# Cross-attention, causal random-feature attention and quantised feed-forward over 1024 tokens

A Trainium2 kernel in raw Bass, and a series of changes to it. Each change is traced through the code, then its result is given.

The kernel handles 1024 tokens as eight groups of 128: it normalises `x`, attends over 257 context rows with a maximum-shifted softmax, runs masked random-feature attention over eight head pairs, and ends with a feed-forward whose activations are rounded to an integer grid. Five engine programs stand in one block, each with its own loops over groups, pairs or steps. High and low parts are split so that each product formed through `three` takes three matmuls, and the PSUM tensors `b0` to `b7` are reused from phase to phase. Loads come from the sync and scalar queues, each on its own semaphore or on one that is waited for at the full total issued so far. Every hand-over between engines is a counted semaphore, and the vector engine also waits on its own steps through `link` and `settle`.

## The inputs

The reference program's inputs, by name, type and shape:

~~~text
x: float32 [32, 32, 256]
ctx_1024: float32 [32, 257, 256]
L0_xattn_Wq: float32 [256, 256]
L0_xattn_bq: float32 [256]
L0_xattn_Wk: float32 [256, 256]
L0_xattn_bk: float32 [256]
L0_xattn_Wv: float32 [256, 256]
L0_xattn_bv: float32 [256]
L0_attn_Wq: float32 [256, 1024]
L0_attn_Wk: float32 [256, 1024]
L0_attn_Wv: float32 [256, 1024]
L0_attn_Wo: float32 [1024, 256]
L0_attn_W_feat: float32 [64, 128]
L0_ffn_w1: float32 [1024, 256]
L0_ffn_w2: float32 [256, 1024]
~~~

## The kernel

This version passes the check below. Parts that the changes do not touch are left out, as marked.

~~~python
from contextlib import ExitStack
import concourse.bass as bass
import numpy as np
from concourse import mybir
F32 = mybir.dt.float32
F32R = mybir.dt.float32r
BF16 = mybir.dt.bfloat16
ALU = mybir.AluOpType
ACT = mybir.ActivationFunctionType
AX = mybir.AxisListType
P = 128
B, T, D = 32, 32, 256
L = 257
NG = B * T // P
BG = P // T
PT = 2 * T
DC = D // P
H, HD, NF = 16, 64, 128
E = H * HD
HALF_E = E // 2
PAIRS = H // 2
STEPS = 2 * PAIRS
HALF = NG // 2
TOK = HALF * P
VW = HD + 1
HID = 4 * D
HC = HID // P
LN_EPS, DEN_EPS, Q_EPS = 1e-5, 1e-6, 1e-5
ROUND = 12582912.0
CB = 3
def build(nc, x, ctx, ctxT, xWq, bq, xWk, bk, xWvT, bv, aWq, aWk, aWv, aWo, Wf, w1T, w2T,
          ident_d, mask_d, seq_d, out):
    with ExitStack() as stack:
        def sem(name):
            return stack.enter_context(nc.semaphore(name))
        def bank(name, shape, dt=F32):
            return stack.enter_context(nc.psum_tensor(name, shape, dt))
# ... lines 38 to 40 left out
            def __init__(self, at):
                self.at = at
            def take(self, name, shape, dt=F32):
                t = nc.alloc_sbuf_tensor_at(name, shape, dt, offset=self.at)
                self.at += (int(np.prod(shape[1:])) * size[dt] + 31) // 32 * 32
                return t
# ... lines 47 to 52 left out
        w2q = keep.take("w2q", [P, HC, D], BF16)
        ident = keep.take("ident", [P, P])
        identb = keep.take("identb", [P, P], BF16)
        mask = keep.take("mask", [P, PT])
# ... lines 57 to 72 left out
        rden = keep.take("rden", [P, 2, 2 * HALF])
        bqk = keep.take("bqk", [P, 4, DC])
        v_aug = Region(keep.at)
        keep_v = v_aug
# ... lines 77 to 102 left out
        xwq = z.take("xwq", [P, DC, D])
        xwk = z.take("xwk", [P, DC, D])
        xwv = z.take("xwv", [P, DC, D])
        bvb = z.take("bvb", [P, D])
# ... lines 107 to 143 left out
        def load_last(eng, b, g0, g1):
            eng.dma_start(cl[T * b:T * (b + 1), g0:g1, :], ctx[:, 2 * P, :].rearrange(
                "(g b) d -> b g d", b=BG)[b:b + 1, g0:g1].broadcast_to([T, g1 - g0, D])
                ).then_inc(ld_cl[(g0 + 1) // 2], 16)
        def qk_bank(j, m):
            return (b7, b6)[m][:, 0:D] if j < 2 else b7[:, m * D:(m + 1) * D]
        def proj_bank(s, t):
            return (b5, b7)[t] if s == 0 else (b0, b1)[t][:]
        ld_x = [sem(f"ld_x{i}") for i in range(3)]
        ld_cl = [sem(f"ld_cl{i}") for i in range(3)]
        ld_m, ld_bq, ld_bk, ld_ident, ld_bv = (sem(n) for n in ("ld_m", "ld_bq", "ld_bk", "ld_ident", "ld_bv"))
        ld_c, ld_wv, ld_xwv, ld_w1, ld_w2, ld_qk, ld_wo = (
            sem(n) for n in ("ld_consts", "ld_wv", "ld_xwv", "ld_w1", "ld_w2",
# ... lines 157 to 174 left out
        sc_mm, sc_bias, sc_exp = sem("sc_mm"), sem("sc_bias"), sem("sc_exp")
        pT_mm, pT_cp = sem("pT_mm"), sem("pT_cp")
        av_mm, av_cp, avT_mm, avT_h, avT_l = (sem(n) for n in ("av_mm", "av_cp", "avT_mm", "avT_h", "avT_l"))
        wv_mm, x1_cp = sem("wv_mm"), sem("x1_cp")
        nT_mm, nT_h, nT_l = sem("nT_mm"), sem("nT_h"), sem("nT_l")
        v_mm, v_cp = sem("v_mm"), sem("v_cp")
        w_split, wo_split = sem("w_split"), sem("wo_split")
        a_mm = sem("a_mm")
        x_h, x_l = sem("x_h"), sem("x_l")
        sq_f, sq_h, sq_l = sem("sq_f"), sem("sq_h"), sem("sq_l")
        f_mm, f_exp = sem("f_mm"), sem("f_exp")
        s_mm, s_mask = sem("s_mm"), sem("s_mask")
        n_mm, n_den, n_rden, n_y = (sem(n) for n in ("n_mm", "n_den", "n_rden", "n_y"))
        out_scale = [sem(f"out_scale{i}") for i in range(2)]
        yT_mm, yT_a, yT_d, o_mm, x2_cp = (sem(n) for n in ("yT_mm", "yT_a", "yT_d", "o_mm", "x2_cp"))
        a_scale, ar_r, aq_r, aqT_mm, aqT_cp = (sem(n) for n in ("a_scale", "ar_r", "aq_r", "aqT_mm", "aqT_cp"))
        h_mm, h_act, h_scale, hr_r, hq_r, hqT_mm, hqT_cp, f2_mm, fin_r = (
            sem(n) for n in ("h_mm", "h_act", "h_scale", "hr_r", "hq_r", "hqT_mm", "hqT_cp", "f2_mm", "fin_r"))
        block = stack.enter_context(nc.Block())
        @block.sync
        def _(sp):
            def load_ctx(g):
                if g >= CB:
                    sp.wait_ge(sc_mm, g - CB + 1)
                sp.dma_start(cT[g % CB][:], ctxT[:, BG * g:BG * (g + 1), :].rearrange(
                    "(c p) b k -> p c b k", p=P)).then_inc(ld_cT[g % CB], 16)
                if g >= CB:
                    sp.wait_ge(av_mm, g - CB + 1)
                sp.dma_start(cn[g % CB][:], ctx[BG * g:BG * (g + 1), 0:2 * P, :].rearrange(
                    "b (p c) d -> p b c d", c=2)).then_inc(ld_cn[g % CB], 16)
            def load_pair(p):
                for t, w in enumerate((aWq, aWk)):
                    sp.dma_start(wp_raw[:, t], w.rearrange("(c p) n -> p c n", p=P)[:, :, p * P:(p + 1) * P]
                                 ).then_inc(ld_qk, 16)
            def load_x(n, g0, g1):
                sp.dma_start(res[:, g0:g1, :], x.rearrange("(g p) d -> p g d", p=P)[:, g0:g1, :]).then_inc(ld_x[n], 16)
            load_x(0, 0, 2)
            sp.dma_start(xwk[:], xWk.rearrange("(c p) d -> p c d", p=P)).then_inc(ld_m, 16)
            load_x(1, 2, 4)
            load_ctx(0)
            sp.dma_start(cT[1][:], ctxT[:, BG:2 * BG, :].rearrange("(c p) b k -> p c b k", p=P)).then_inc(ld_cT[1], 16)
            load_x(2, 4, NG)
            sp.dma_start(cn[1][:], ctx[BG:2 * BG, 0:2 * P, :].rearrange("b (p c) d -> p b c d", c=2)
                         ).then_inc(ld_cn[1], 16)
            sp.dma_start(cT[2][:], ctxT[:, 2 * BG:3 * BG, :].rearrange("(c p) b k -> p c b k", p=P)
                         ).then_inc(ld_cT[2], 16)
            sp.dma_start(cn[2][:], ctx[2 * BG:3 * BG, 0:2 * P, :].rearrange("b (p c) d -> p b c d", c=2)
                         ).then_inc(ld_cn[2], 16)
            sp.dma_start(wv_raw[:], aWv.rearrange("(c p) n -> p c n", p=P)).then_inc(ld_wv, 16)
            for g in range(3, NG):
                if g == NG - 2:
                    load_pair(0)
                    sp.dma_start(mask[:], mask_d).then_inc(ld_c, 16)
                    sp.dma_start(feat[0:HD, :], Wf).then_inc(ld_c, 16)
                    sp.dma_start(feat[HD:P, :], Wf).then_inc(ld_c, 16)
                load_ctx(g)
                if g in (3, 4):
                    for b in range(BG):
                        load_last(sp, b, 2 * g - 4, 4 * g - 8)
            sp.wait_ge(av_cp, NG)
            sp.dma_start(w1_raw[:], w1T.rearrange("(c p) n -> p c n", p=P)).then_inc(ld_w1, 16)
            sp.dma_start(w2_raw[:], w2T.rearrange("(c p) n -> p c n", p=P)).then_inc(ld_w2, 16)
            sp.dma_start(wo[:], aWo.rearrange("(c p) n -> p c n", p=P)).then_inc(ld_wo, 16)
            for p in range(1, PAIRS):
                sp.wait_ge(w_split, p * 2)
                load_pair(p)
            outv = out.rearrange("(g p) d -> g p d", p=P)
            for g in range(NG):
                sp.wait_ge(fin_r, g + 1)
                sp.dma_start(outv[g], fin[g % 2][:]).then_inc(stored[g % 2], 16)
            for s in stored:
                sp.wait_ge(s, 16 * NG // 2)
        @block.gpsimd
        def _(pool):
            nc.gpsimd.memset(ones[:], 1.0).then_inc(setup_pool, 1)
            nc.gpsimd.memset(va[:, :, :, HD:VW], 1.0).then_inc(setup_pool, 1)
            def x_rstd(j):
                pool.wait_ge(ln_var[0], j + 1)
                nc.gpsimd.tensor_tensor(lnr[:, 0, 2 * j:2 * j + 2], lnv[:, 0, 2 * j:2 * j + 2],
                                        mh[:, 0:2], ALU.pow).then_inc(ln_rstd[0], 1)
            def add_bias(g):
                pool.wait_ge(ln_out[0], g + 1)
                if g == 0:
                    pool.wait_ge(ld_bv, 16)
                nc.gpsimd.tensor_tensor(res[:, g, :], res[:, g, :], bvb[:], ALU.add).then_inc(res_b, 1)
            def rstd(n, g):
                pool.wait_ge(ln_var[n], g + 1)
                nc.gpsimd.tensor_tensor(lnr[:, n, g:g + 1], lnv[:, n, g:g + 1], mh[:, 0:1],
                                        ALU.pow).then_inc(ln_rstd[n], 1)
# ... lines 264 to 276 left out
            def split_pair(p, waits):
                if waits is not None:
                    pool.wait_ge(a_mm, waits)
                pool.wait_ge(ld_qk, p * 32 + 32)
                nc.gpsimd.tensor_copy(wp_hi[:], wp_raw[:]).then_inc(w_split, 1)
                pool.wait_ge(w_split, p * 2 + 1)
                nc.gpsimd.tensor_tensor(wp_lo[:], wp_raw[:], wp_hi[:].bitcast(F32), ALU.subtract).then_inc(w_split, 1)
# ... lines 284 to 296 left out
            def squares_low(s):
                for t in range(2):
                    pool.wait_ge(sq_f, 2 * s + t + 1)
                    pool.wait_ge(sq_h, 2 * s + t + 1)
                    if s >= 2:
                        pool.wait_ge(f_mm, 4 * (s - 2) + 2 * t + 2)
                    nc.gpsimd.tensor_tensor(sq_lo[s % 2][t][:], sq[s % 2][t][:], sq_hi[s % 2][t][:].bitcast(F32),
                                            ALU.subtract).then_inc(sq_l, 1)
# ... lines 305 to 315 left out
            def split_wo(k):
                if k == 0:
                    pool.wait_ge(ld_wo, 16)
                at = slice(2 * k, 2 * k + 2)
                nc.gpsimd.tensor_copy(wo_hi[:, at], wo[:, at]).then_inc(wo_split, 1)
                pool.wait_ge(wo_split, 2 * k + 1)
                nc.gpsimd.tensor_tensor(wo_lo[:, at], wo[:, at], wo_hi[:, at].bitcast(F32),
                                        ALU.subtract).then_inc(wo_split, 1)
# ... lines 324 to 333 left out
            def round_a(g):
                pool.wait_ge(a_scale, g + 1)
                if g >= 1:
                    pool.wait_ge(aq_r, g)
                nc.gpsimd.tensor_scalar(xr3[:], xn3[:], qsc[:, 2, g:g + 1], ROUND, ALU.mult, ALU.add).then_inc(ar_r, 1)
            def round_h(g):
                pool.wait_ge(h_scale, g + 1)
                if g >= 1:
                    pool.wait_ge(hq_r, g)
                nc.gpsimd.tensor_scalar(hr[:], hid[g % 2][:], qsc[:, 6, g:g + 1], ROUND, ALU.mult,
                                        ALU.add).then_inc(hr_r, 1)
# ... lines 345 to 351 left out
        def _(act):
            def copy(dst, src):
                return nc.scalar.activation(dst, src, ACT.Copy)
            def xT(j):
                act.wait_ge(xT_mm, j + 1)
                if j >= 2:
                    act.wait_ge(qk_mm, 2 * j - 2)
                copy(xT_hi[:, :, (j % 2) * 2 * P:(j % 2 + 1) * 2 * P], b5.rearrange("p (c n) -> p c n", c=DC)
                     ).then_inc(xT_h, 1)
            def qk(j):
                at = (j % 2) * 2 * P
                for m in range(DC):
                    act.wait_ge(qk_mm, 2 * j + m + 1 if j < 2 else 2 * j + 2)
                    if j == 0 and m == 0:
                        act.wait_ge(u_cp, 1)
                    nc.scalar.activation(qkT[j // 2][:, m, at:at + 2 * P], qk_bank(j, m), ACT.Identity,
                                         bias=bqk[:, 2, m:m + 1]).then_inc(qk_cp, 1)
            def exp(g):
                act.wait_ge(sc_bias, g + 1)
                if g >= 2:
                    act.wait_ge(pT_mm, g - 1)
                    act.wait_ge(av_cp, g - 1)
                nc.scalar.activation(prob[g % 2][:, 0:L], b1[:, 0:L], ACT.Exp, bias=sm[:, 2, g:g + 1],
                                     accum_out=sm[:, 3, g:g + 1]).then_inc(sc_exp, 1)
            def pTc(g):
                act.wait_ge(pT_mm, g + 1)
                if g >= 1:
                    act.wait_ge(av_mm, g)
                copy(pT[:], b3[:, 0:2 * P]).then_inc(pT_cp, 1)
            def avT(g):
                act.wait_ge(avT_mm, g + 1)
                if g >= 1:
                    act.wait_ge(wv_mm, g)
                copy(avT_hi[:], b4[:, D:2 * D]).then_inc(avT_h, 1)
            def nT(g):
                act.wait_ge(nT_mm, g + 1)
                copy(nT_hi[:, :, g * P:(g + 1) * P], b3[:, D:2 * D]).then_inc(nT_h, 1)
            def vcopy(g, hh):
                act.wait_ge(v_mm, 2 * g + hh + 1)
                if g == 0:
                    act.wait_ge(setup_pool, 2)
                copy(va[:, g, hh * 8:hh * 8 + 8, 0:HD], (b2[:], b6)[hh].rearrange("p (h d) -> p h d", d=HD)
                     ).then_inc(v_cp, 1)
            def weight_sum(n, raw, junk_out, load):
                act.wait_ge(load, 16)
                nc.scalar.activation(junk_out, raw, ACT.Abs, accum_out=wsum[:, n:n + 1]).then_inc(w_sum, 1)
            def squares(s, *ts):
                for t in ts or (0, 1):
                    act.wait_ge(a_mm, s * 2 + 1 + t)
                    if s >= 2:
                        act.wait_ge(sq_l, 2 * (s - 2) + t + 1)
                        act.wait_ge(f_mm, 4 * (s - 2) + 2 * t + 2)
                    nc.scalar.activation(sq[s % 2][t][:], proj_bank(s, t), ACT.Square).then_inc(sq_f, 1)
                    nc.scalar.activation(sq_hi[s % 2][t][:], proj_bank(s, t), ACT.Square).then_inc(sq_h, 1)
            def split_wv(hh):
                if hh == 0:
                    act.wait_ge(ld_wv, 16)
                cols = slice(HALF_E * hh, HALF_E * (hh + 1))
                copy(wv_hi[:, :, cols], wv_raw[:, :, cols]).then_inc(wv_h, 1)
            act.dma_start(xwq[:], xWq.rearrange("(c p) d -> p c d", p=P)).then_inc(ld_m, 16)
            act.dma_start(bqk[:, 0, :], bq).then_inc(ld_bq, 16)
            act.dma_start(ident[:], ident_d).then_inc(ld_ident, 16)
            act.dma_start(bqk[:, 1, :], bk).then_inc(ld_bk, 16)
            act.dma_start(xwv[:], xWvT.rearrange("(c p) d -> p c d", p=P)).then_inc(ld_xwv, 16)
            for b in range(BG):
                load_last(act, b, 0, 2)
            act.dma_start(bvb[:], bv.rearrange("(a d) -> a d", a=1).broadcast_to([P, D])).then_inc(ld_bv, 16)
            act.wait_ge(m_mm, 1)
            copy(m_hi[:], b4.rearrange("p (c d) -> p c d", c=DC)).then_inc(m_h, 1)
            xT(0)
            qk(0)
            xT(1)
            for i in range(NG + 3):
                if i == NG + 1:
                    squares(0, 0)
                if 0 <= i - 1 < NG:
                    avT(i - 1)
                if 0 <= i - 2 < NG:
                    nT(i - 2)
                if i < NG:
                    exp(i)
                if i == 0:
                    qk(1)
                if 0 <= i - 3 < NG:
                    vcopy(i - 3, 0)
                if i < NG:
                    pTc(i)
                if i == 2:
                    split_wv(0)
                    split_wv(1)
                if i == 2 or i == 4:
                    xT((i + 2) // 2)
                if i == 3 or i == 5:
                    qk((i + 1) // 2)
                if i == NG + 1:
                    squares(0, 1)
                if 0 <= i - 3 < NG:
                    vcopy(i - 3, 1)
            def features(s):
                if s >= 2:
                    act.wait_ge(s_mm, s - 1)
                for t in range(2):
                    for a in range(2):
                        act.wait_ge(f_mm, 4 * s + 2 * t + a + 1)
                        nc.scalar.activation(phi[s % 2][t][a][:], (b2, b3)[a][:], ACT.Exp).then_inc(f_exp, 1)
            for i in range(1, STEPS + 1):
                if i < STEPS:
                    squares(i)
                features(i - 1)
                if i == 1:
                    weight_sum(0, w1_raw[:], w1q[:], ld_w1)
                if i == 2:
                    weight_sum(1, w2_raw[:], w2q[:], ld_w2)
            def yTc(g):
                if g >= 2:
                    act.wait_ge(o_mm, g - 1)
                for c in range(2):
                    act.wait_ge(yT_mm, 2 * g + c + 1)
                    copy(yT_hi[g % 2][:, 4 * c:4 * c + 4, :], (b0, b1)[c][:]).then_inc(yT_a, 1)
            def cast_a(g):
                act.wait_ge(ar_r, g + 1)
                if g >= 1:
                    act.wait_ge(aqT_mm, g)
                nc.scalar.activation(aq[:], xr3[:], ACT.Copy, bias=-ROUND).then_inc(aq_r, 1)
            def aqTc(g):
                act.wait_ge(aqT_mm, g + 1)
                if g >= 1:
                    act.wait_ge(h_mm, 2 * g)
                copy(aqT[:], b3[:].bitcast(BF16)[:, 0:D]).then_inc(aqT_cp, 1)
            def gelu(g):
                if g >= 2:
                    act.wait_ge(hr_r, g - 1)
                act.wait_ge(out_scale[0], g + 1)
                for c in range(2):
                    act.wait_ge(h_mm, 2 * g + c + 1)
                    nc.scalar.activation(hid[g % 2][:, 512 * c:512 * c + 512], b45[:, c, :], ACT.Gelu,
                                         scale=qsc[:, 3, g:g + 1]).then_inc(h_act, 1)
            def cast_h(g):
                act.wait_ge(hr_r, g + 1)
                if g >= 1:
                    act.wait_ge(hqT_mm, g)
                nc.scalar.activation(hq[:], hr[:], ACT.Copy, bias=-ROUND).then_inc(hq_r, 1)
            def hqTc(g):
                act.wait_ge(hqT_mm, g + 1)
                if g >= 1:
                    act.wait_ge(f2_mm, g)
                copy(hqT[:], b6.bitcast(BF16)).then_inc(hqT_cp, 1)
# ... lines 499 to 513 left out
        def _(dve):
            count = [0]
            def link(ins):
                count[0] += 1
                ins.then_inc(dve_step, 1)
                dve.wait_ge(dve_step, count[0])
            def mark(ins):
                count[0] += 1
                ins.then_inc(dve_step, 1)
            def settle():
                dve.wait_ge(dve_step, count[0])
# ... lines 525 to 533 left out
            def normalise(dst, n, g):
                dve.wait_ge(ln_rstd[n], g // 2 + 1 if n == 0 else g + 1)
                return nc.vector.tensor_scalar(dst, res[:, g, :], lnm[:, n, g, 0:1], lnr[:, n, g:g + 1],
                                               ALU.subtract, ALU.mult)
            def x_norm(g):
                if g >= HALF:
                    dve.wait_ge(xT_mm, (g - HALF) // 2 + 1)
                    dve.wait_ge(t_sum, g - HALF + 1)
                normalise(xn[:, g % HALF, :], 0, g).then_inc(ln_out[0], 1)
            def xT(j):
                dve.wait_ge(xT_h, j + 1)
                if j >= 2:
                    dve.wait_ge(qk_mm, 2 * j - 2)
                at = slice((j % 2) * 2 * P, (j % 2 + 1) * 2 * P)
                nc.vector.tensor_tensor(xT_lo[:, :, at], b5.rearrange("p (c n) -> p c n", c=DC),
                                        xT_hi[:, :, at].bitcast(F32), ALU.subtract).then_inc(xT_l, 1)
            def t_dot(g):
                dve.wait_ge(ln_out[0], g + 1)
                dve.wait_ge(xT_mm, g // 2 + 1)
                nc.vector.tensor_tensor_reduce(xn[:, g % HALF, :], xn[:, g % HALF, :], v1b[:, 0:D], 1.0, 0.0, ALU.mult,
                                               ALU.add, sm[:, 6, g:g + 1]).then_inc(t_sum, 1)
            def t_bias(j):
                t_dot(2 * j)
                t_dot(2 * j + 1)
                dve.wait_ge(t_sum, 2 * j + 2)
                link(nc.vector.tensor_scalar(sm[:, 5, 2 * j:2 * j + 2], sm[:, 6, 2 * j:2 * j + 2],
                                             v1b[:, D:D + 1], None, ALU.add))
            nc.vector.memset(mh[:], -0.5).then_inc(setup_dve, 1)
            nc.vector.memset(neg_half[:].bitcast(F32), -0.5).then_inc(setup_dve, 1)
            dve.wait_ge(ld_x[0], 16)
            stats(0, 0, 2)
            x_norm(0)
            x_norm(1)
            dve.wait_ge(ld_x[1], 16)
            stats(0, 2, 4)
            dve.wait_ge(m_h, 1)
            nc.vector.tensor_tensor(m_lo[:], b4.rearrange("p (c d) -> p c d", c=DC), m_hi[:].bitcast(F32),
                                    ALU.subtract).then_inc(m_l, 1)
            xT(0)
            x_norm(2)
            x_norm(3)
            dve.wait_ge(u_mm, 1)
            nc.vector.tensor_copy(bqk[:, 2, :], b2[:, 0:2 * DC].rearrange("p (c t) -> p c t", c=DC)[:, :, 0]
                                  ).then_inc(u_cp, 1)
            dve.wait_ge(v1_mm, 1)
            nc.vector.tensor_copy(v1b[:], b3[:, 0:D + 2]).then_inc(v1_cp, 1)
            dve.wait_ge(v1_cp, 1)
            t_bias(0)
            xT(1)
            def avT(g):
                dve.wait_ge(avT_h, g + 1)
                if g >= 1:
                    dve.wait_ge(wv_mm, g)
                nc.vector.tensor_tensor(avT_lo[:], b4[:, D:2 * D], avT_hi[:].bitcast(F32),
                                        ALU.subtract).then_inc(avT_l, 1)
            def softmax_bias(g):
                dve.wait_ge(sc_mm, g + 1)
                link(nc.vector.tensor_reduce(sm[:, 0, g:g + 1], b1[:, 0:L], AX.X, ALU.max))
                link(nc.vector.tensor_tensor(sm[:, 1, g:g + 1], sm[:, 0, g:g + 1], sm[:, 5, g:g + 1], ALU.add))
                nc.vector.tensor_tensor(sm[:, 2, g:g + 1], sm[:, 5, g:g + 1], sm[:, 1, g:g + 1],
                                        ALU.subtract).then_inc(sc_bias, 1)
            def avc(g):
                dve.wait_ge(av_mm, g + 1)
                if g >= 1:
                    dve.wait_ge(avT_mm, g)
                if g in (0, 2, 4):
                    dve.wait_ge(ld_cl[g // 2], 16 * BG)
                nc.vector.scalar_tensor_tensor(out=av[:], in0=cl[:, g, :], scalar=prob[g % 2][:, L - 1:L],
                                               in1=b4[:, 0:D], op0=ALU.mult, op1=ALU.add).then_inc(av_cp, 1)
            def x1(g):
                dve.wait_ge(wv_mm, g + 1)
                dve.wait_ge(res_b, g + 1)
                nc.vector.scalar_tensor_tensor(out=res[:, g, :], in0=b0[:, 0:D], scalar=sm[:, 4, g:g + 1],
                                               in1=res[:, g, :], op0=ALU.mult, op1=ALU.add).then_inc(x1_cp, 1)
            def x2_norm(g):
                if g >= 2:
                    dve.wait_ge(nT_mm, g - 1)
                normalise(xn2[g % 2][:], 1, g).then_inc(ln_out[1], 1)
            def nT(g):
                dve.wait_ge(nT_h, g + 1)
                nc.vector.tensor_tensor(nT_lo[:, :, g * P:(g + 1) * P], b3[:, D:2 * D].rearrange("p (c n) -> p c n", c=DC),
                                        nT_hi[:, :, g * P:(g + 1) * P].bitcast(F32), ALU.subtract).then_inc(nT_l, 1)
            def inverse_sum(g):
                dve.wait_ge(sc_exp, g + 1)
                mark(nc.vector.reciprocal(sm[:, 4, g:g + 1], sm[:, 3, g:g + 1]))
            def weight_scales():
                dve.wait_ge(w_bc, 1)
                nc.vector.tensor_scalar(wsum[:, 2:4], b5[:, 508:510], 1.0 / (D * HID), Q_EPS, ALU.mult,
                                        ALU.max).then_inc(w_scale, 1)
                dve.wait_ge(w_scale, 1)
                for at, half in ((4, 0.5), (6, -0.5)):
                    nc.vector.tensor_scalar(wsum[:, at:at + 2], wsum[:, 2:4], half, None, ALU.mult).then_inc(w_half, 1)
            def copies(s, *ts):
                for t in ts or (0, 1):
                    dve.wait_ge(sq_h, 2 * s + t + 1)
                    if s >= 2:
# ... lines 630 to 634 left out
            def split_features():
                link(nc.vector.tensor_copy(feat_hi[:], feat[:]))
                mark(nc.vector.tensor_tensor(feat_lo[:], feat[:], feat_hi[:].bitcast(F32), ALU.subtract))
            def split_wv_low(hh, c):
                dve.wait_ge(wv_h, hh + 1)
                cols = slice(HALF_E * hh, HALF_E * (hh + 1))
                nc.vector.tensor_tensor(wv_lo[:, c, cols], wv_raw[:, c, cols], wv_hi[:, c, cols].bitcast(F32),
                                        ALU.subtract).then_inc(wv_l, 1)
            for i in range(NG + 3):
# ... lines 644 to 660 left out
                if 0 <= i - 1 < NG:
# ... lines 662 to 665 left out
                    x2_norm(i - 1)
                if i == 2 or i == 4:
                    xT((i + 2) // 2)
                if i == 3 or i == 5:
                    t_bias((i + 1) // 2)
                if i < NG:
# ... lines 672 to 675 left out
                if i == 1:
                    x_norm(4)
                    x_norm(5)
                if i == 2:
                    split_wv_low(0, 0)
                    split_wv_low(0, 1)
                if i == 3:
                    x_norm(6)
                    x_norm(7)
                if i == 6:
                    nc.vector.tensor_copy(identb[:], ident[:]).then_inc(id_cp, 1)
                    dve.wait_ge(ld_c, 48)
                    split_features()
                if i == NG + 1:
                    copies(0, 1)
            def masked(s):
                dve.wait_ge(s_mm, s + 1)
                if s >= 2:
                    dve.wait_ge(n_mm, s - 1)
                nc.vector.tensor_tensor(
                    smk[s % 2][:], b45[:, s % 2, :].rearrange("p (g n) -> p g n", n=PT),
                    mask[:].rearrange("p (a n) -> p a n", a=1).broadcast_to([P, 2 * HALF, PT]),
                    ALU.mult).then_inc(s_mask, 1)
# ... lines 699 to 720 left out
            def yTc(g):
                if g >= 2:
                    dve.wait_ge(o_mm, g - 1)
                for c in range(2):
                    dve.wait_ge(yT_a, 2 * g + c + 1)
                    nc.vector.tensor_tensor(yT_lo[g % 2][:, 4 * c:4 * c + 4, :].rearrange("p c n -> p (c n)"),
                                            (b0, b1)[c][:], yT_hi[g % 2][:, 4 * c:4 * c + 4, :].bitcast(F32).rearrange(
                                                "p c n -> p (c n)"), ALU.subtract).then_inc(yT_d, 1)
# ... lines 729 to 734 left out
            def x2(g):
                dve.wait_ge(o_mm, g + 1)
                nc.vector.tensor_tensor(res[:, g, :], b2[:, 0:D], res[:, g, :], ALU.add).then_inc(x2_cp, 1)
                dve.wait_ge(x2_cp, g + 1)
                stats(2, g, g + 1)
            def scales(k, n, g, ready):
                link(nc.vector.tensor_scalar(qsc[:, k + 1, g:g + 1], qsc[:, k, g:g + 1], Q_EPS, 1.0 / 127.0,
                                             ALU.max, ALU.mult))
                nc.vector.reciprocal(qsc[:, k + 2, g:g + 1], qsc[:, k + 1, g:g + 1]).then_inc(ready, 1)
                nc.vector.tensor_scalar(qsc[:, k + 3, g:g + 1], qsc[:, k + 1, g:g + 1], wsum[:, 2 + n:3 + n],
                                        None, ALU.mult).then_inc(out_scale[n], 1)
            def quant_a(g):
                if g >= 1:
                    dve.wait_ge(ar_r, g)
                normalise(xn3[:], 2, g).then_inc(ln_out[2], 1)
                dve.wait_ge(ln_out[2], g + 1)
                link(nc.vector.tensor_reduce(qsc[:, 0, g:g + 1], xn3[:], AX.X, ALU.max, apply_absolute_value=True))
                scales(0, 0, g, a_scale)
            def quant_h(g):
                dve.wait_ge(h_act, 2 * g + 2)
                link(nc.vector.tensor_reduce(qsc[:, 4, g:g + 1], hid[g % 2][:], AX.X, ALU.max,
                                             apply_absolute_value=True))
                scales(4, 1, g, h_scale)
            def final(g):
                dve.wait_ge(f2_mm, g + 1)
                dve.wait_ge(out_scale[1], g + 1)
                if g >= 2:
                    dve.wait_ge(stored[g % 2], 16 * (g // 2))
                nc.vector.scalar_tensor_tensor(out=fin[g % 2][:], in0=b7[:, 0:D], scalar=qsc[:, 7, g:g + 1],
                                               in1=res[:, g, :], op0=ALU.mult, op1=ALU.add).then_inc(fin_r, 1)
            for i in range(NG + 4):
                if 0 <= i - 4 < NG:
                    final(i - 4)
                if 0 <= i - 2 < NG:
                    quant_h(i - 2)
                if i < NG:
                    x2(i)
                if i + 1 < NG:
                    yTc(i + 1)
                if i < NG:
                    quant_a(i)
        @block.tensor
        def _(pe):
            def three(acc, l_hi, l_lo, r_hi, r_lo, first, last):
                pe.matmul(acc, l_hi, r_lo, start=first, stop=False)
                pe.matmul(acc, l_lo, r_hi, start=False, stop=False)
                return pe.matmul(acc, l_hi, r_hi, start=False, stop=last)
            def warm(n):
                for _ in range(n):
                    pe.matmul(b1[:, 0:P], ones[:], ones[:], start=True, stop=True)
            pe.wait_ge(setup_pool, 1)
            warm(20)
            pe.wait_ge(ld_m, 32)
            for m in range(DC):
                for c in range(DC):
                    mm = pe.matmul(b4[:, m * D:(m + 1) * D], xwq[:, c, m * P:(m + 1) * P], xwk[:, c, :],
                                   start=(c == 0), stop=(c == DC - 1))
            mm.then_inc(m_mm, 1)
            def bias_u():
                pe.wait_ge(ld_bq, 16)
                for m in range(DC):
                    for c in range(DC):
                        mm = pe.matmul(b2[:, 2 * m:2 * m + 2], xwk[:, c, m * P:(m + 1) * P],
                                       bqk[:, 0, c:c + 1].broadcast_to([P, 2]), start=(c == 0), stop=(c == DC - 1))
                mm.then_inc(u_mm, 1)
            def bias_v1():
                pe.wait_ge(ld_bk, 16)
                for c in range(DC):
                    pe.matmul(b3[:, 0:D], bqk[:, 1, c:c + 1].broadcast_to([P, P]), xwq[:, c, :],
                              start=(c == 0), stop=(c == DC - 1))
                for c in range(DC):
                    mm = pe.matmul(b3[:, D:D + 2], bqk[:, 1, c:c + 1].broadcast_to([P, P]),
                                   bqk[:, 0, c:c + 1].broadcast_to([P, 2]), start=(c == 0), stop=(c == DC - 1))
                mm.then_inc(v1_mm, 1)
            def xT(j):
                pe.wait_ge(ln_out[0], 2 * j + 2)
                if j == 0:
                    pe.wait_ge(ld_ident, 16)
                if j >= 1:
                    pe.wait_ge(xT_l, j)
                for k in range(2):
                    for c in range(DC):
                        mm = pe.transpose(b5[:, c * D + k * P:c * D + (k + 1) * P],
                                          xn[:, (2 * j + k) % HALF, c * P:(c + 1) * P], ident[:])
                mm.then_inc(xT_mm, 1)
            def qk(j):
                pe.wait_ge(xT_l, j + 1)
                if j == 0:
                    pe.wait_ge(m_l, 1)
                if j >= 1:
                    pe.wait_ge(qk_cp, 2 * j)
                at = slice((j % 2) * 2 * P, (j % 2 + 1) * 2 * P)
                for m in range(DC):
                    for c in range(DC):
                        mm = three(qk_bank(j, m), m_hi[:, c, m * P:(m + 1) * P], m_lo[:, c, m * P:(m + 1) * P],
                                   xT_hi[:, c, at], xT_lo[:, c, at], c == 0, c == DC - 1)
                    mm.then_inc(qk_mm, 1)
            def scores(g):
                if g % 2 == 0:
                    pe.wait_ge(qk_cp, g + 2)
                pe.wait_ge(ld_cT[g % CB], 16 * (g // CB + 1))
                if g >= 1:
                    pe.wait_ge(sc_exp, g)
                for c in range(DC):
# ... lines 839 to 843 left out
            def pTt(g):
                pe.wait_ge(sc_exp, g + 1)
                if g >= 1:
                    pe.wait_ge(pT_cp, g)
                if g >= 2:
                    pe.wait_ge(nT_l, g - 1)
                for c in range(2):
                    mm = pe.transpose(b3[:, c * P:(c + 1) * P], prob[g % 2][:, c:2 * P:2], ident[:])
                mm.then_inc(pT_mm, 1)
            def avm(g):
# ... lines 854 to 862 left out
            def avTt(g):
                pe.wait_ge(av_cp, g + 1)
                if g >= 1:
                    pe.wait_ge(avT_l, g)
                for c in range(DC):
                    mm = pe.transpose(b4[:, D + c * P:D + (c + 1) * P], av[:, c * P:(c + 1) * P], ident[:])
                mm.then_inc(avT_mm, 1)
            def wv(g):
                pe.wait_ge(avT_l, g + 1)
                if g == 0:
                    pe.wait_ge(split1, 3)
                if g >= 1:
                    pe.wait_ge(x1_cp, g)
                for c in range(DC):
                    mm = three(b0[:, 0:D], avT_hi[:, c, :], avT_lo[:, c, :], xwv_hi[:, c, :], xwv_lo[:, c, :],
                               c == 0, c == DC - 1)
                mm.then_inc(wv_mm, 1)
            def nT(g):
                pe.wait_ge(ln_out[1], g + 1)
                pe.wait_ge(pT_cp, min(g + 2, NG))
                if g >= 1:
                    pe.wait_ge(nT_l, g)
                for c in range(DC):
                    mm = pe.transpose(b3[:, D + c * P:D + (c + 1) * P], xn2[g % 2][:, c * P:(c + 1) * P], ident[:])
                mm.then_inc(nT_mm, 1)
            def values(g, hh):
                pe.wait_ge(nT_l, g + 1)
                if g == 0:
                    pe.wait_ge(wv_l, 2 * hh + 2)
                    pe.wait_ge((u_cp, qk_cp)[hh], (1, 4)[hh])
                if g >= 1:
                    pe.wait_ge(v_cp, 2 * g + hh - 1)
                for c in range(DC):
                    mm = three((b2[:], b6)[hh], nT_hi[:, c, g * P:(g + 1) * P], nT_lo[:, c, g * P:(g + 1) * P],
                               wv_hi[:, c, 512 * hh:512 * (hh + 1)], wv_lo[:, c, 512 * hh:512 * (hh + 1)],
                               c == 0, c == DC - 1)
                mm.then_inc(v_mm, 1)
            def project(s, h, ts=(0, 1)):
                for t in ts:
                    for c in range(DC):
                        mm = three(proj_bank(s, t), wp_hi[:, t, c, :], wp_lo[:, t, c, :],
                                   nT_hi[:, c, TOK * h:TOK * (h + 1)], nT_lo[:, c, TOK * h:TOK * (h + 1)],
                                   c == 0, c == DC - 1)
                    mm.then_inc(a_mm, 1)
            xT(0)
            bias_u()
            warm(4)
            qk(0)
            bias_v1()
            xT(1)
            for i in range(NG + 3):
                if i < NG:
                    scores(i)
                if i == 0:
                    qk(1)
                if i == NG + 1:
                    pe.wait_ge(w_split, 2)
                    pe.wait_ge(xT_l, 4)
                    project(0, 0, (0,))
                if 0 <= i - 1 < NG:
                    avTt(i - 1)
                if 0 <= i - 2 < NG:
                    nT(i - 2)
                if 0 <= i - 3 < NG:
                    values(i - 3, 0)
                if 0 <= i - 1 < NG:
                    wv(i - 1)
                if i == 2 or i == 4:
                    xT((i + 2) // 2)
                if i == 3 or i == 5:
                    qk((i + 1) // 2)
                if i < NG:
                    pTt(i)
                if i == NG + 1:
                    pe.wait_ge(qk_cp, 8)
                    project(0, 0, (1,))
                if 0 <= i - 3 < NG:
                    values(i - 3, 1)
                if i < NG:
                    avm(i)
            def exponents(s, t):
                h = s % 2
                pe.wait_ge(x_l, 2 * s + t + 1)
                pe.wait_ge(sq_l, 2 * s + t + 1)
                terms = ((feat_hi, x_hi[h][t]), (feat_lo, x_hi[h][t]), (feat_hi, x_lo[h][t]),
# ... lines 948 to 999 left out
            def yTt(g):
                pe.wait_ge(n_y, 4 * PAIRS - 2 if g < HALF else 4 * PAIRS)
                for c in range(2):
                    if g >= 1:
                        pe.wait_ge(yT_d, 2 * g - 1 + c)
                    for k in range(4):
                        mm = pe.transpose((b0, b1)[c][:, k * P:(k + 1) * P], y[:, g, (4 * c + k) * P:(4 * c + k + 1) * P],
                                          ident[:])
                    mm.then_inc(yT_mm, 1)
            exponents(STEPS - 1, 0)
# ... lines 1010 to 1027 left out
            def aqTt(g):
                pe.wait_ge(aq_r, g + 1)
                if g >= 1:
                    pe.wait_ge(aqT_cp, g)
                for c in range(DC):
                    mm = pe.transpose(b3[:].bitcast(BF16)[:, c * P:(c + 1) * P], aq[:, c * P:(c + 1) * P], identb[:])
                mm.then_inc(aqT_mm, 1)
# ... lines 1035 to 1045 left out
            def hqTt(g):
                pe.wait_ge(hq_r, g + 1)
                if g >= 1:
                    pe.wait_ge(hqT_cp, g)
                for c in range(HC):
                    mm = pe.transpose(b6.bitcast(BF16)[:, c * P:(c + 1) * P], hq[:, c * P:(c + 1) * P], identb[:])
                mm.then_inc(hqT_mm, 1)
# ... lines 1053 to 1075 left out
def kernel(**inputs):
# ... lines 1077 to 1083 left out
    data = {
        "x": a["x"].reshape(B * T, D), "ctx": ctx, "ctxT": ctx.transpose(2, 0, 1),
        "xWq": a["L0_xattn_Wq"], "bq": a["L0_xattn_bq"].reshape(DC, P).T, "xWk": a["L0_xattn_Wk"], "bk": a["L0_xattn_bk"].reshape(DC, P).T,
        "xWvT": a["L0_xattn_Wv"].T, "bv": a["L0_xattn_bv"],
        "aWq": a["L0_attn_Wq"], "aWk": a["L0_attn_Wk"], "aWv": a["L0_attn_Wv"], "aWo": a["L0_attn_Wo"],
        "Wf": a["L0_attn_W_feat"], "w1T": a["L0_ffn_w1"].T, "w2T": a["L0_ffn_w2"].T,
        "ident_d": np.eye(P, dtype=np.float32),
        "mask_d": causal.astype(np.float32) / NF,
        "seq_d": (rows[:, None] // T == np.arange(BG)[None, :]).astype(np.float32),
# ... lines 1093 to 1095 left out
    for name, v in data.items():
        v = np.ascontiguousarray(v)
        arrays[f"in_{name}"] = v
        args[name] = nc.dram_tensor(f"in_{name}", v.shape, F32, kind="ExternalInput").ap()
    args["out"] = nc.dram_tensor("out", (B * T, D), F32, kind="ExternalOutput").ap()
# ... lines 1101 to 1104 left out
~~~

## The check

Each version is built for the chip and then run in the instruction-level simulator with its race detector on. The run must end, and the outputs must be finite and agree with the reference within bounds. A version can fail by a data race (a PSUM bank conflict among them), a semaphore race, a deadlock, NaN or inf, wrong values, a read of memory that it has not written, or a refusal by the build. The simulator fills memory that was never written with NaN and refuses most reads of bytes that still belong to an earlier tile.

## Change 1, to the kernel above

~~~diff
--- before.py
+++ after.py
@@ -208,8 +208,8 @@
                                  ).then_inc(ld_qk, 16)
             def load_x(n, g0, g1):
                 sp.dma_start(res[:, g0:g1, :], x.rearrange("(g p) d -> p g d", p=P)[:, g0:g1, :]).then_inc(ld_x[n], 16)
+            sp.dma_start(xwk[:], xWk.rearrange("(c p) d -> p c d", p=P)).then_inc(ld_m, 16)
             load_x(0, 0, 2)
-            sp.dma_start(xwk[:], xWk.rearrange("(c p) d -> p c d", p=P)).then_inc(ld_m, 16)
             load_x(1, 2, 4)
             load_ctx(0)
             sp.dma_start(cT[1][:], ctxT[:, BG:2 * BG, :].rearrange("(c p) b k -> p c b k", p=P)).then_inc(ld_cT[1], 16)
@@ -409,9 +409,9 @@
                 cols = slice(HALF_E * hh, HALF_E * (hh + 1))
                 copy(wv_hi[:, :, cols], wv_raw[:, :, cols]).then_inc(wv_h, 1)
             act.dma_start(xwq[:], xWq.rearrange("(c p) d -> p c d", p=P)).then_inc(ld_m, 16)
+            act.dma_start(bqk[:, 1, :], bk).then_inc(ld_bk, 16)
+            act.dma_start(ident[:], ident_d).then_inc(ld_ident, 16)
             act.dma_start(bqk[:, 0, :], bq).then_inc(ld_bq, 16)
-            act.dma_start(ident[:], ident_d).then_inc(ld_ident, 16)
-            act.dma_start(bqk[:, 1, :], bk).then_inc(ld_bk, 16)
             act.dma_start(xwv[:], xWvT.rearrange("(c p) d -> p c d", p=P)).then_inc(ld_xwv, 16)
             for b in range(BG):
                 load_last(act, b, 0, 2)
@@ -570,11 +570,11 @@
             nc.vector.tensor_tensor(m_lo[:], b4.rearrange("p (c d) -> p c d", c=DC), m_hi[:].bitcast(F32),
                                     ALU.subtract).then_inc(m_l, 1)
             xT(0)
-            x_norm(2)
-            x_norm(3)
             dve.wait_ge(u_mm, 1)
             nc.vector.tensor_copy(bqk[:, 2, :], b2[:, 0:2 * DC].rearrange("p (c t) -> p c t", c=DC)[:, :, 0]
                                   ).then_inc(u_cp, 1)
+            x_norm(2)
+            x_norm(3)
             dve.wait_ge(v1_mm, 1)
             nc.vector.tensor_copy(v1b[:], b3[:, 0:D + 2]).then_inc(v1_cp, 1)
             dve.wait_ge(v1_cp, 1)
@@ -783,7 +783,7 @@
                 for _ in range(n):
                     pe.matmul(b1[:, 0:P], ones[:], ones[:], start=True, stop=True)
             pe.wait_ge(setup_pool, 1)
-            warm(20)
+            warm(10)
             pe.wait_ge(ld_m, 32)
             for m in range(DC):
                 for c in range(DC):
@@ -799,6 +799,7 @@
                 mm.then_inc(u_mm, 1)
             def bias_v1():
                 pe.wait_ge(ld_bk, 16)
+                pe.wait_ge(ld_bq, 16)
                 for c in range(DC):
                     pe.matmul(b3[:, 0:D], bqk[:, 1, c:c + 1].broadcast_to([P, P]), xwq[:, c, :],
                               start=(c == 0), stop=(c == DC - 1))
@@ -904,11 +905,10 @@
                                    nT_hi[:, c, TOK * h:TOK * (h + 1)], nT_lo[:, c, TOK * h:TOK * (h + 1)],
                                    c == 0, c == DC - 1)
                     mm.then_inc(a_mm, 1)
+            bias_v1()
             xT(0)
             bias_u()
-            warm(4)
             qk(0)
-            bias_v1()
             xT(1)
             for i in range(NG + 3):
                 if i < NG:
~~~

The change reorders the opening loads, runs `bias_v1` ahead of `xT(0)` with an added `ld_bq` wait, trims the `warm` matmuls, and moves the `u_cp` copy ahead of `x_norm(2)`. Two things are to be checked: whether `bias_v1` reads `bqk` and `xwq` only after their loads land, and whether `u_mm` is reached without needing `ln_out[0]` counts from `x_norm(2)` and `x_norm(3)`.

`bias_v1` reads `bqk[:, 1, c:c + 1]`, `xwq[:, c, :]` and `bqk[:, 0, c:c + 1]`. On the tensor engine the load waits ahead of it are `pe.wait_ge(ld_m, 32)`, then its own `pe.wait_ge(ld_bk, 16)` and `pe.wait_ge(ld_bq, 16)`. `ld_m` gains 16 from `xwq` and 16 from `xwk`, so 32 needs both complete, and `ld_bk` and `ld_bq` each count one load. All three operands are in SBUF before the first matmul, whatever order the queues issue them in.

`u_mm` comes from the last matmul of `bias_u`, which follows `bias_v1` and `xT(0)`. Tensor `xT(0)` waits for `ln_out[0]` 2, given by `x_norm(0)` and `x_norm(1)`, and for `ld_ident` 16; `bias_u` adds `ld_bq` 16. Ahead of its `u_mm` wait the vector engine needs `m_h` 1 and `xT_h` 1; scalar gives these from `m_mm` 1 and `xT_mm` 1. The tensor engine first asks for `ln_out[0]` 4 in `xT(1)`, after `qk(0)`, and `qk(0)` needs only `xT_l` 1 and `m_l` 1, both produced ahead of the `u_mm` wait. No circle forms.

Verdict: it passes the check.

Result: the version passed the check.

## Change 2, on top of change 1

~~~diff
--- before.py
+++ after.py
@@ -799,7 +799,6 @@
                 mm.then_inc(u_mm, 1)
             def bias_v1():
                 pe.wait_ge(ld_bk, 16)
-                pe.wait_ge(ld_bq, 16)
                 for c in range(DC):
                     pe.matmul(b3[:, 0:D], bqk[:, 1, c:c + 1].broadcast_to([P, P]), xwq[:, c, :],
                               start=(c == 0), stop=(c == DC - 1))
@@ -905,10 +904,11 @@
                                    nT_hi[:, c, TOK * h:TOK * (h + 1)], nT_lo[:, c, TOK * h:TOK * (h + 1)],
                                    c == 0, c == DC - 1)
                     mm.then_inc(a_mm, 1)
-            bias_v1()
             xT(0)
             bias_u()
+            warm(4)
             qk(0)
+            bias_v1()
             xT(1)
             for i in range(NG + 3):
                 if i < NG:
~~~

The change returns `bias_v1` to its place after `qk(0)`, drops its `ld_bq` wait, and restores `warm(4)` before `qk(0)`. Two things are to be checked: whether an earlier tensor-engine wait on `ld_bq` covers the read of `bqk[:, 0]` in `bias_v1`, and whether `v1_mm` is reached without needing anything the vector engine does after its `v1_mm` wait.

The tensor engine's opening order is now `xT(0)`, `bias_u()`, `warm(4)`, `qk(0)`, `bias_v1()`, `xT(1)`. `bias_u` begins with `pe.wait_ge(ld_bq, 16)`, and `ld_bq` counts the single `bq` load, whose full increment is 16. Matmuls on the tensor engine start in program order, so each matmul of `bias_v1` stands behind that wait. Its other operands are covered by `pe.wait_ge(ld_bk, 16)` inside it and by `pe.wait_ge(ld_m, 32)` ahead of the first products. The read of `bqk[:, 0]` is ordered after the load.

`v1_mm` needs the calls ahead of it to finish. `xT(0)` waits for `ln_out[0]` 2 from `x_norm(0)` and `x_norm(1)`; `qk(0)` waits for `xT_l` 1 and `m_l` 1. The vector engine issues both of those, from `xT(0)` and the `m_lo` subtraction, ahead of its `u_mm` and `v1_mm` waits. What follows the `v1_mm` wait is the `v1b` copy, `t_bias(0)` and `xT(1)`; `xT(1)` gives `xT_l` 2, first asked for by tensor `qk(1)` inside the loop. `warm(4)` touches only `b1` and `ones`.

Verdict: it passes the check.

Result: the version passed the check.

## Change 3, on top of change 2

~~~diff
--- before.py
+++ after.py
@@ -904,11 +904,10 @@
                                    nT_hi[:, c, TOK * h:TOK * (h + 1)], nT_lo[:, c, TOK * h:TOK * (h + 1)],
                                    c == 0, c == DC - 1)
                     mm.then_inc(a_mm, 1)
+            bias_v1()
             xT(0)
             bias_u()
-            warm(4)
             qk(0)
-            bias_v1()
             xT(1)
             for i in range(NG + 3):
                 if i < NG:
~~~

The change moves the `bias_v1` call ahead of `xT(0)` and `bias_u`, and removes `warm(4)`. Two things are to be checked: whether a wait ahead of `bias_v1` in its new position orders its read of `bqk[:, 0]` after the `bq` load, and whether `b3` keeps the `bias_v1` result until the copy into `v1b` has read it.

In the new order the tensor engine passes `pe.wait_ge(setup_pool, 1)` and `pe.wait_ge(ld_m, 32)`, forms the products in `b4`, and enters `bias_v1`, whose only wait is `pe.wait_ge(ld_bk, 16)`. Its second loop multiplies into `b3[:, D:D + 2]` with `bqk[:, 0, c:c + 1]` as the moving operand. That row is written by `act.dma_start(bqk[:, 0, :], bq)`, which increments `ld_bq`. The only tensor wait on `ld_bq` is in `bias_u`, two calls later.

The scalar queue issues `xwq`, `bk`, `ident`, then `bq`. `ld_m` at 32 and `ld_bk` at 16 report loads issued before or beside `bq`, and the Trainium skill, "DMA: Bandwidth & Descriptors", states that completion is not FIFO per issuing engine and that only the full 16 means that a load's data has landed. The matmul can read `bqk[:, 0]` while the load is still writing it.

At `b3` the order is kept: `pTt(0)` waits for `sc_exp` 1, which needs `sc_bias` from `softmax_bias(0)`, defined and called behind `dve.wait_ge(v1_cp, 1)`. The unordered read of `bqk[:, 0]` remains, and it is a data race.

Verdict: it fails with a data race.

Result: the version failed with a data race.

~~~text
RaceCondition: Single-core race (core 0)
READ(bqk_75) without proper synchronization with prior op WRITE(bqk_75) that updates ld_bq to 16, but this READ only waited on ld_bq >= 0. The prior op is SDMA packets on HWDGE queue of Activation (qActDynamicHW) engines 0,1,2,3,4,5,6,7,8,9,10,11,12,13,14,15 (#3 on engine 0).
Prior Instruction I-590 : ACT DMACopy out=[dt.float32@bqk_75_set:[[8, 128], [1, 2]]] in=[dt.float32@in_bq_set:[[2, 128], [1, 2]]] queue=qActDynamicHW mode=Copy oob_is_err=True cce_op=AluOpType.bypass single_packet=False ant_dge_precooked=True  update:S[ld_bq]+=16
Current Instruction I-2191 :  PE Matmult out=[dt.float32@b3_set+256:[[512, 128], [1, 2]]] in=[dt.float32@bqk_75_set:[[8, 128], [0, 2]], dt.float32@bqk_75_set+2:[[8, 128], [0, 128]]] start_tensor_calc=True stop_tensor_calc=False tile_size=(128, 128) tile_position=(0, 0) 
~~~
